# A change to a kernel

A Trainium2 kernel in raw Bass. Each change is traced through the code before it is run; then its result is given, and at the end why.

## The inputs

From the reference program:

~~~python
kernel_name = 'mk_xattn_ffn_d4_seqx_r4_09db22'
~~~

The reference program's inputs, by name, type and shape:

~~~text
x: float32 [4, 512, 256]
ctx_1024: float32 [4, 64, 256]
L0_xattn_Wq: float32 [256, 256]
L0_xattn_bq: float32 [256]
L0_xattn_Wkv: float32 [256, 512]
L0_xattn_bkv: float32 [512]
L0_xattn_Wo: float32 [256, 256]
L0_xattn_bo: float32 [256]
L0_ffn_router_w: float32 [256, 8]
L0_ffn_gate_proj: float32 [8, 256, 704]
L0_ffn_up_proj: float32 [8, 256, 704]
L0_ffn_down_proj: float32 [8, 704, 256]
L1_xattn_fm_w: float32 [16, 16]
L1_xattn_fm_b: float32 [16]
L1_xattn_fc_w: float32 [256, 512]
L1_xattn_fc_b: float32 [256]
L1_ffn_w_ln1: float32 [256]
L1_ffn_w_ln2: float32 [256]
L1_ffn_W_kvd: float32 [256, 64]
L1_ffn_W_qd: float32 [256, 64]
L1_ffn_W_ku: float32 [64, 128]
L1_ffn_W_qu: float32 [64, 128]
L1_ffn_W_vu: float32 [64, 256]
L1_ffn_W_ropeq: float32 [64, 128]
L1_ffn_W_ropek: float32 [256, 128]
L1_ffn_W_o: float32 [256, 256]
L1_ffn_Wg_s: float32 [256, 256]
L1_ffn_Wu_s: float32 [256, 256]
L1_ffn_Wd_s: float32 [256, 256]
L1_ffn_Wg_r: float32 [7, 256, 256]
L1_ffn_Wu_r: float32 [7, 256, 256]
L1_ffn_Wd_r: float32 [7, 256, 256]
L1_ffn_W_router: float32 [256, 7]
L1_ffn_routing_bias: float32 [7]
L2_ffn_w_gate: float32 [704, 256]
L2_ffn_w_up: float32 [704, 256]
L2_ffn_w_down: float32 [256, 704]
L3_xattn_w_q: float32 [256, 256]
L3_xattn_b_q: float32 [256]
L3_xattn_w_k: float32 [256, 256]
L3_xattn_b_k: float32 [256]
L3_xattn_w_v: float32 [256, 256]
L3_xattn_b_v: float32 [256]
L3_xattn_w_o: float32 [256, 256]
L3_xattn_b_o: float32 [256]
L3_ffn_Wg: float32 [256, 8]
L3_ffn_W1: float32 [8, 256, 512]
L3_ffn_W2: float32 [8, 256, 512]
L3_ffn_W3: float32 [8, 512, 256]
~~~

## The kernel

This version passes the check below. Parts that the changes do not touch are left out, as marked.

~~~python
from contextlib import ExitStack
import numpy as np
import concourse.bass as bass
from concourse import mybir
ALU = mybir.AluOpType
ACT = mybir.ActivationFunctionType
F32 = mybir.dt.float32
BF16 = mybir.dt.bfloat16
I32 = mybir.dt.int32
U32 = mybir.dt.uint32
AX_X = mybir.AxisListType.X
P = 128
B, S, D = 4, 512, 256
T = B * S // P
TB = S // P
KC = D // P
L = 64
H, HD = 16, 16
HC = H // KC
# ... lines 20 to 22 left out
NE = 8
TOP = 2
LN_EPS, RMS_EPS, L2_EPS = 1e-5, 1e-5, 1e-12
# ... lines 26 to 31 left out
def _constants():
    p = np.arange(P)
    parts = {
# ... lines 35 to 45 left out
        "tiles": np.tile(np.arange(T), (P, 1)),
        "place": p[:, None],
        "iota64": np.tile(np.arange(L), (P, 1)),
# ... lines 49 to 63 left out
class Semaphores:
# ... lines 65 to 71 left out
    def __call__(self, name):
        self.made.append(self.nc.alloc_semaphore(f"{self.tag}_{name}"))
        return self.made[-1]
def bcast(ap, axis, n):
    ap = ap.unsqueeze(axis)
    shape = list(ap.shape)
    shape[axis] = n
    return ap.broadcast_to(shape)
# ... lines 80 to 83 left out
def build(nc, ctx, ins, out):
    def sb(name, shape, dt=F32):
        return ctx.enter_context(nc.sbuf_tensor(name, shape, dt))
    consts = sb("consts", [P, ins["consts"].shape[1]])
    def const(k):
        return consts[:, CONST[k][0]:CONST[k][1]]
    ident, ones = const("ident"), const("ones")
    x = sb("x", [P, T, D])
    inner = sb("inner", [P, T, D])
    xn = sb("xn", [P, T, D])
    xnT = sb("xnT", [P, KC, T * P])
    ctx_tok = sb("ctx_tok", [L, B, D])
# ... lines 96 to 149 left out
    with ExitStack() as st:
        sem = Semaphores(nc, st, "p")
        loaded, zeroed, tr_done, tr_copied, prep = (sem(n) for n in (
            "loaded", "zeroed", "tr", "trc", "prep"))
        tp = st.enter_context(nc.psum_tensor("ctx_tp", [P, KC, B * L], F32))
# ... lines 155 to 158 left out
            def _(sp):
                sp.dma_start(consts[:], ins["consts"]).then_inc(loaded, 16)
                sp.dma_start(x[:], ins["x"].rearrange("b (t p) d -> p (b t) d", p=P)).then_inc(loaded, 16)
                sp.dma_start(ctx_load[:], ins["ctx_1024"].rearrange("b l d -> (b l) d")
                             .rearrange("(k p) d -> p k d", p=P)).then_inc(loaded, 16)
                sp.dma_start(ctx_tok[:], ins["ctx_1024"].rearrange("b l d -> l b d")).then_inc(loaded, 16)
                sp.dma_start(w.fmb_row[:], ins["L1_xattn_fm_b"].partition_broadcast(P)).then_inc(loaded, 16)
                for dst, src in loads:
                    sp.dma_start(dst, src).then_inc(loaded, 16)
            @block.gpsimd
            def _(pool):
                pool.wait_ge(zeroed, 1)
                for h in range(HC):
                    pool.dma_start(w.fm[h * HD:(h + 1) * HD, h * HD:(h + 1) * HD],
                                   ins["L1_xattn_fm_wT"]).then_inc(diag, 16)
                    pool.dma_start(w.fmb[h * HD:(h + 1) * HD, :],
                                   ins["L1_xattn_fm_b"].rearrange("(p a) -> p a", a=1)).then_inc(diag, 16)
                pool.wait_ge(diag, 32 * HC)
            @block.vector
            def _(dve):
                nc.vector.memset(w.fm[:], 0.0).then_inc(zeroed, 1)
                dve.wait_ge(loaded, 16 * n_first)
                nc.vector.tensor_copy(ident_h[:], ident).then_inc(prep, 1)
                nc.vector.tensor_copy(causal_h[:], const("causal")).then_inc(prep, 1)
                nc.vector.tensor_copy(before_h[:], const("before")).then_inc(prep, 1)
                nc.vector.tensor_copy(ones_h[:], ones).then_inc(prep, 1)
                dve.wait_ge(diag, 32 * HC)
                nc.vector.tensor_scalar(w.fmb_neg[:], w.fmb[:], -1.0, None, ALU.mult).then_inc(prep, 1)
                dve.wait_ge(tr_done, 1)
                nc.vector.tensor_copy(ctxT[:].rearrange("p k b l -> p k (b l)"), tp[:]).then_inc(prep, 1)
                for k in range(KC):
                    nc.vector.tensor_copy(ctxT2[:, k], bcast(tp[:, k, :].rearrange("p (b l) -> p b l", b=B), 2, 2))\
                        .then_inc(prep, 1)
            @block.tensor
            def _(pe):
                pe.wait_ge(loaded, 16 * n_first)
                for t in range(B * L // P):
                    for k in range(KC):
                        last = nc.tensor.transpose(tp[:, k, t * P:(t + 1) * P], ctx_load[:, t, k * P:(k + 1) * P], ident)
                last.then_inc(tr_done, 1)
    def normalise(tag, x, xn, rms_weight=None, router=None, stats=None, stats_of_xn=None):
        with ExitStack() as st:
            sem = Semaphores(nc, st, tag)
            tmp = lambda n, s: st.enter_context(nc.sbuf_tensor(f"{tag}_{n}", s, F32))
            stats_done, step, rooted, xn_ready, turned, copied = (sem(n) for n in (
# ... lines 204 to 206 left out
            m2, root, rstd = tmp("m2", [P, T]), tmp("root", [P, T]), tmp("rstd", [P, T])
            tp = [st.enter_context(nc.psum_tensor(f"{tag}_tp{j}", [P, KC, P], F32)) for j in range(4)]
# ... lines 209 to 252 left out
                def _(act):
                    act.preload_act_table(ACT.Sqrt)
                    act.wait_ge(step, 8 if rms_weight is None else 9)
                    nc.scalar.activation(root[:], var[:], ACT.Sqrt).then_inc(rooted, 1)
                    for t in range(T if stats_of_xn is None else 0):
                        act.wait_ge(turned, t + 1)
                        nc.scalar.copy(xnT[:, :, t * P:(t + 1) * P], tp[t % 4][:]).then_inc(copied, 1)
# ... lines 260 to 279 left out
    def cross_attention(tag, wq, wk, wv, wo, bq, bk, bv, bo, features=False):
# ... lines 281 to 284 left out
        with ExitStack() as st:
            sem = Semaphores(nc, st, tag)
            tmp = lambda n, s: st.enter_context(nc.sbuf_tensor(f"{tag}_{n}", s, F32))
            ps = lambda n, s: st.enter_context(nc.psum_tensor(f"{tag}_{n}", s, F32))
            kd = tmp("kd", [P, B, SG, KC, HC, L])
            vd = tmp("vd", [P, B, PAIRS, 2, VD])
            sc = [ps(f"sc{j}", [P, KC, HC * L]) for j in range(2)]
# ... lines 292 to 321 left out
                def _(act):
                    if features:
                        act.wait_ge(k_made, 1)
                        for s in range(SG):
                            nc.scalar.activation(kT[:, s].rearrange("p c b l -> p c (b l)"), qb[:], ACT.Exp,
                                                 bias=(w.fmb, w.fmb_neg)[s][:, 0:1], scale=(1.0, -1.0)[s])\
                                .then_inc(k_done, 1)
                        for b in range(B):
                            act.wait_ge(v_done, b + 1)
                            for s in range(SG):
                                nc.scalar.activation(vt[:, b, :, s * HD:(s + 1) * HD],
                                                     vz[:, b, :].rearrange("p (h d) -> p h d", d=HD), ACT.Exp,
                                                     scale=(1.0, -1.0)[s]).then_inc(v_exp, 1)
                @block.gpsimd
                def _(pool):
                    nc.gpsimd.tensor_tensor(x[:], x[:], bcast(bo[:], 1, T), ALU.add)
# ... lines 338 to 379 left out
            q_made, q_done, sc_made, max_done, less_done, exp_done, sum_done, rec_done, pt_made, pt_half, o_made, \
                o_done, ot_made, ot_done, y_made, added = (sem(n) for n in (
# ... lines 382 to 513 left out
                    def add(t):
                        dve.wait_ge(y_made, t + 1)
                        nc.vector.tensor_tensor(x[:, t, :], yb[:], x[:, t, :], ALU.add).then_inc(added, 1)
# ... lines 517 to 544 left out
    def latent_attention(tag, x):
# ... lines 546 to 548 left out
        with ExitStack() as st:
            sem = Semaphores(nc, st, tag)
            tmp = lambda n, s: st.enter_context(nc.sbuf_tensor(f"{tag}_{n}", s, F32))
            ps = lambda n, s: st.enter_context(nc.psum_tensor(f"{tag}_{n}", s, F32))
# ... lines 553 to 567 left out
                def _(pool):
                    for t in (qa, qr, ka, kx, kr):
                        nc.gpsimd.memset(t[:], 0.0).then_inc(laid, 1)
                    nc.gpsimd.memset(va[:], 1.0).then_inc(laid, 1)
                @block.vector
                def _(dve):
                    heads = lambda m: m.rearrange("p (c h d) -> p c h d", c=KC, d=HH)
                    dve.wait_ge(laid, 6)
                    nc.vector.tensor_copy(qa[:, :, :, 0:HH], heads(w.qu[:]))
                    nc.vector.tensor_copy(qa[:, :, :, HH:HD], heads(w.ropeq[:]))
                    nc.vector.tensor_copy(ka[:, :, :, 0:HH], heads(w.ku[:]))
                    q = HH // 2
                    nc.vector.tensor_scalar(qr[:, :, :, HH:HH + q], heads(w.ropeq[:])[:, :, :, q:HH], -1.0, None, ALU.mult)
                    nc.vector.tensor_copy(qr[:, :, :, HH + q:HD], heads(w.ropeq[:])[:, :, :, 0:q])
                    for k in range(KC):
                        rk = heads(w.ropek[:, k, :])
                        nc.vector.tensor_copy(kx[:, k, :, :, HH:HD], rk)
                        nc.vector.tensor_scalar(kr[:, k, :, :, HH:HH + q], rk[:, :, :, q:HH], -1.0, None, ALU.mult)
                        nc.vector.tensor_copy(kr[:, k, :, :, HH + q:HD], rk[:, :, :, 0:q])
            with ExitStack() as s2:
                sem2 = Semaphores(nc, s2, f"{tag}p")
                ps2 = lambda n, s: s2.enter_context(nc.psum_tensor(f"{tag}p_{n}", s, F32))
# ... lines 590 to 603 left out
                with nc.Block() as block:
# ... lines 605 to 641 left out
                    def _(act):
                        with act.Fori(0, B) as b:
                            for n in range(2):
                                act.wait_ge(lat_made, b * 2 + n + 1)
                                nc.scalar.copy(lat[n][:], lp[n][:]).then_inc(lat_done, 1)
                            act.wait_ge(v_made, b + 1)
                            nc.scalar.copy(va[:, bass.ts(b, TB), :, 0:HD].rearrange("p t h d -> p (t h) d"),
                                           vp[:].rearrange("p t (h d) -> p (t h) d", d=HD)).then_inc(v_done, 1)
                    @block.vector
                    def _(dve):
                        for free in (k_done, q_done, *split_done):
                            dve.sem_inc(free, 1)
                        def rotate(o):
                            dve.wait_ge(ka_made, o + 1)
                            dve.wait_ge(k_done, o + 1)
                            nc.vector.tensor_tensor(t1[0], pa[0][:], const("cos"), ALU.mult).then_inc(cos_k, 1)
                            dve.wait_ge(kr_made, o + 1)
                            nc.vector.tensor_tensor(t2[0], pr_[0][:], const("sin"), ALU.mult).then_inc(sin_k, 1)
                            dve.wait_ge(qa_made, o + 1)
                            dve.wait_ge(q_done, o + 1)
                            nc.vector.tensor_tensor(t1[1], pa[1][:], const("cos"), ALU.mult).then_inc(cos_q, 1)
                            dve.wait_ge(qr_made, o + 1)
                            nc.vector.tensor_tensor(t2[1], pr_[1][:], const("sin"), ALU.mult).then_inc(sin_q, 1)
# ... lines 665 to 692 left out
                    def _(pool):
                        with pool.Fori(0, B * KC) as o:
                            for n, (both, done) in enumerate(((sin_k, k_done), (sin_q, q_done))):
                                pool.wait_ge(both, o + 2)
                                pool.wait_ge(split_done[n], o + 1)
                                nc.gpsimd.tensor_tensor(whole[n], t1[n], t2[n], ALU.add).then_inc(done, 1)
                    @block.sync
                    def _(sp):
                        for n in range(2):
                            for j in range(2):
                                sp.sem_inc(stored[n][j], 16)
# ... lines 704 to 718 left out
            with ExitStack() as s2:
                sem2 = Semaphores(nc, s2, f"{tag}a")
                ps2 = lambda n, s: s2.enter_context(nc.psum_tensor(f"{tag}a_{n}", s, F32))
# ... lines 722 to 725 left out
                sc = [ps2(f"sc{q}", [P, S]) for q in range(TB)]
                tp = [ps2(f"tp{n}", [P, TB, P]) for n in range(3)]
# ... lines 728 to 730 left out
                sc_made, max_done, exp_done, t_made, t_copied, o_made, rec_done, y_done = (sem2(n) for n in (
                    "sc", "max", "exp", "t", "tc", "o", "rec", "y"))
                HEADS = B * H
                with nc.Block() as block:
                    @block.sync
                    def _(sp):
                        for o in range(2, B * KC):
                            sp.wait_ge(sc_made, (o - 1) * HC * TB)
                            sp.wait_ge(stack_in, o * STACKED)
                            load_stacks(sp, o)
                    @block.vector
                    def _(dve):
                        def maxima(n):
                            for m, q in enumerate(reversed(range(TB))):
                                dve.wait_ge(sc_made, n * TB + m + 1)
                                nc.vector.tensor_reduce(nm[:, q:q + 1], sc[q][:, 0:(q + 1) * P], AX_X, ALU.max,
                                                        negate=True).then_inc(max_done, 1)
                        def copy(n):
                            dve.wait_ge(t_made, n * 3 + 2)
                            nc.vector.tensor_copy(pT[:, 4:7, :], tp[1][:, 0:3, :]).then_inc(t_copied, 1)
                        def divide(n):
                            dve.wait_ge(o_made, n + 1)
                            nc.vector.reciprocal(rc[:], ob[:, :, HD]).then_inc(rec_done, 1)
                            dve.wait_ge(rec_done, n + 1)
                            nc.vector.tensor_tensor(
                                y[:, bass.ts(within(n >> 4, B), TB), :].rearrange("p t (h d) -> p t h d", d=HD)[:, :, n & 15, :],
                                ob[:, :, 0:HD], bcast(rc[:], 2, HD), ALU.mult).then_inc(y_done, 1)
# ... lines 758 to 765 left out
                    def _(act):
                        act.preload_act_table(ACT.Exp)
                        with act.Fori(0, HEADS) as n:
                            for m, q in enumerate(reversed(range(TB))):
                                act.wait_ge(max_done, n * TB + m + 1)
                                nc.scalar.activation(pr[:, q, 0:(q + 1) * P], sc[q][:, 0:(q + 1) * P], ACT.Exp,
                                                     bias=nm[:, q:q + 1]).then_inc(exp_done, 1)
                            for g in (0, 2):
                                act.wait_ge(t_made, n * 3 + g + 1)
                                k = len(GROUPS[g])
                                nc.scalar.copy(pT[:, 4 * g:4 * g + k, :] if g < 2 else pT[:, 7:10, :], tp[g][:, 0:k, :])\
                                    .then_inc(t_copied, 1)
                    @block.tensor
                    def _(pe):
# ... lines 780 to 788 left out
                        def turn(n):
                            for g, blocks in enumerate(GROUPS):
                                pe.wait_ge(exp_done, n * TB + (1, 2, 4)[g])
# ... lines 792 to 815 left out
    def project_tokens(tag, y, wo, x):
        with ExitStack() as st:
            sem = Semaphores(nc, st, tag)
            yT = [st.enter_context(nc.sbuf_tensor(f"{tag}_yT{j}", [P, KC, P], F32)) for j in range(2)]
            tp = [st.enter_context(nc.psum_tensor(f"{tag}_tp{j}", [P, KC, P], F32)) for j in range(2)]
            op = [st.enter_context(nc.psum_tensor(f"{tag}_op{j}", [P, D], F32)) for j in range(2)]
            turned, copied, made, added = sem("turned"), sem("copied"), sem("made"), sem("added")
            with nc.Block() as block:
                @block.tensor
                def _(pe):
# ... lines 826 to 832 left out
                    for t in range(T):
# ... lines 834 to 836 left out
                        if t >= 2:
                            pe.wait_ge(added, t - 1)
# ... lines 839 to 843 left out
                def _(act):
                    for t in range(T):
                        act.wait_ge(turned, t + 1)
                        if t >= 2:
                            act.wait_ge(made, t - 1)
                        nc.scalar.copy(yT[t % 2][:], tp[t % 2][:]).then_inc(copied, 1)
                @block.vector
                def _(dve):
                    for t in range(T):
                        dve.wait_ge(made, t + 1)
                        nc.vector.tensor_tensor(x[:, t, :], op[t % 2][:], x[:, t, :], ALU.add).then_inc(added, 1)
                        if t:
                            dve.wait_ge(added, t)
                            nc.vector.bn_stats(st6[:, t - 1, :], x[:, t - 1, :])
                    dve.wait_ge(added, T)
                    nc.vector.bn_stats(st6[:, T - 1, :], x[:, T - 1, :])
    def experts(tag, layer, x, wr, w_gate, w_up, w_down, F, rms_weight=None, shared=False, bias=None, outer=None,
# ... lines 861 to 865 left out
        with ExitStack() as st:
            tmp = lambda n, s, dt=F32: st.enter_context(nc.sbuf_tensor(f"{tag}_{n}", s, dt))
# ... lines 868 to 877 left out
            with ExitStack() as s2:
                sem = Semaphores(nc, s2, tag)
                got = s2.enter_context(nc.sbuf_tensor(f"{tag}_got", [P, RING, D], F32))
                shr = s2.enter_context(nc.sbuf_tensor(f"{tag}_shr", [P, T, D], F32)) if shared else None
                used, shr_got = sem("used"), sem("shr")
# ... lines 883 to 887 left out
                        def _(pe):
                            beside.turn(pe)
                        @block.scalar
                        def _(act):
                            beside.copy(act)
                    @block.gpsimd
                    def _(pool):
                        if beside is not None:
                            beside.clear(pool)
                        for n in range(T * TOP):
                            if n >= RING:
                                pool.wait_ge(used, n - RING + 1 + (1 if shared else 0))
                            pool.indirect_dma_start(got[:, n % RING, :], None, y_slots[0:NB * P, :], bass.IndirectOffsetOnAxis(
                                ap=slot[n % TOP][:, n // TOP:n // TOP + 1], axis=0)).then_inc(rows_got[n % RING], 16)
                    @block.sync
                    def _(sp):
                        if beside is not None:
                            beside.load(sp)
                        if shared:
                            sp.dma_start(shr[:], y_slots[0:NS * P, :].rearrange("(t p) d -> p t d", p=P)).then_inc(shr_got, 16)
# ... lines 908 to 927 left out
    def route(tag, lp, E, NS, wt, slot, owner, token, bias, x, outer):
        NB = NS + ROUTED
        with ExitStack() as st:
            sem = Semaphores(nc, st, f"{tag}r")
            tmp = lambda n, s, dt=F32: st.enter_context(nc.sbuf_tensor(f"{tag}r_{n}", s, dt))
            ps = lambda n, s: st.enter_context(nc.psum_tensor(f"{tag}r_{n}", s, F32))
            lg, lb = tmp("lg", [P, T, NE]), tmp("lb", [P, T, NE])
            m8, i8, i8f = tmp("m8", [P, T, 8]), tmp("i8", [P, T, 8], U32), tmp("i8f", [P, T, 8])
            oh = [tmp(f"oh{k}", [P, T, NE]) for k in range(TOP)]
# ... lines 937 to 950 left out
            sent, hot, token_made = sem("sent"), sem("hot"), sem("token")
            lg_done, prob_done, max_done, idx_done, step, ranked, counted, weighed = (sem(n) for n in (
                "lgd", "prob", "max", "idx", "step", "rank", "count", "wt"))
            with nc.Block() as block:
                @block.tensor
                def _(pe):
# ... lines 957 to 965 left out
                    pe.wait_ge(hot, 3 * TOP)
# ... lines 967 to 972 left out
                def _(sp):
                    sp.dma_start(x_rows.rearrange("(t p) d -> p t d", p=P), xn[:]).then_inc(sent, 16)
                    sp.wait_ge(sent, 16)
                @block.gpsimd
                def _(pool):
                    if outer is not None:
                        nc.gpsimd.tensor_tensor(outer[:], outer[:], x[:], ALU.add)
                @block.scalar
                def _(act):
                    if bias is not None:
                        act.wait_ge(lg_done, 2)
                        nc.scalar.activation(lg[:, :, 0:E], lb[:, :, 0:E], ACT.Sigmoid).then_inc(prob_done, 1)
                    else:
                        act.wait_ge(weighed, 1)
                        for k in range(TOP):
                            nc.scalar.activation(wt[k][:], diff[:], ACT.Sigmoid, scale=(1.0, -1.0)[k]).then_inc(weighed, 1)
                @block.vector
                def _(dve):
                    if E < NE:
                        nc.vector.memset(lg[:], NEG).then_inc(lg_done, 1)
                    if bias is not None:
                        nc.vector.tensor_tensor(lb[:, :, 0:E], lp[:, :, 0:E], bcast(bias[:], 1, T), ALU.add).then_inc(lg_done, 1)
# ... lines 995 to 998 left out
                    for t in range(T):
                        nc.vector.max(m8[:, t, :], lg[:, t, :]).then_inc(max_done, 1)
                    for t in range(T):
                        dve.wait_ge(max_done, t + 1)
                        nc.vector.max_index(i8[:, t, :], m8[:, t, :], lg[:, t, :]).then_inc(idx_done, 1)
                    dve.wait_ge(idx_done, T)
                    nc.vector.tensor_copy(i8f[:], i8[:]).then_inc(step, 1)
                    dve.wait_ge(step, 1)
                    for k in range(TOP):
                        nc.vector.tensor_tensor(oh[k][:], bcast(i8f[:, :, k], 2, NE), bcast(const("iota8"), 1, T),
                                                ALU.is_equal).then_inc(step, 1)
                    dve.wait_ge(step, 3)
                    nc.vector.tensor_tensor(both[:], oh[0][:], oh[1][:], ALU.add).then_inc(step, 1)
                    if bias is None:
                        nc.vector.tensor_tensor(diff[:], m8[:, :, 0], m8[:, :, 1], ALU.subtract).then_inc(weighed, 1)
                    else:
                        nc.vector.tensor_tensor(diff[:], m8[:, :, 0], m8[:, :, 1], ALU.add).then_inc(weighed, 1)
                        dve.wait_ge(weighed, 1)
                        nc.vector.reciprocal(tot[:], diff[:]).then_inc(weighed, 1)
# ... lines 1018 to 1023 left out
                    nc.vector.tensor_tensor(over[:], bcast(cnt[:], 2, T), bcast(const("full"), 1, NE), ALU.is_gt).then_inc(step, 1)
                    dve.wait_ge(step, 6)
                    nc.vector.tensor_reduce(nb[:], over[:], AX_X, ALU.add).then_inc(step, 1)
# ... lines 1027 to 1030 left out
                    nc.vector.tensor_reduce(first[:], part[:], AX_X, ALU.add).then_inc(step, 1)
# ... lines 1032 to 1041 left out
                    for k in range(TOP):
                        nc.vector.tensor_tensor(pick[k][:], oh[k][:], base[:], ALU.mult).then_inc(step, 1)
                    nc.vector.tensor_tensor(past[:, 0:NB, 0:E - 1], bcast(const("iotab")[:, 0:NB], 2, E - 1),
                                            bcast(first[:, 1:E], 1, NB), ALU.is_ge).then_inc(step, 1)
                    dve.wait_ge(step, 13)
                    for k in range(TOP):
                        nc.vector.tensor_reduce(sf[k][:], pick[k][:], AX_X, ALU.add).then_inc(step, 1)
                    dve.wait_ge(step, 14)
                    nc.vector.tensor_reduce(own[:, 0:NB], past[:, 0:NB, 0:E - 1], AX_X, ALU.add).then_inc(step, 1)
# ... lines 1051 to 1067 left out
                    if NS:
                        nc.vector.memset(owner[:, 0:NS], E)
                        nc.vector.tensor_scalar(token[:, 0:NS], const("full"), const("place"), None, ALU.add)
                    dve.wait_ge(step, 28)
                    for k in range(TOP):
                        nc.vector.tensor_tensor(at_hot[k][:], bcast(at[k][:], 2, ROUTED), bcast(const("iotab")[:, NS:NB], 1, T),
                                                ALU.is_equal).then_inc(step, 1)
                    for k in range(TOP):
                        nc.vector.tensor_tensor(place_hot[k][:], bcast(place[k][:], 2, P), bcast(const("iota128"), 1, T),
                                                ALU.is_equal).then_inc(hot, 1)
                    dve.wait_ge(step, 30)
                    for k in range(TOP):
                        nc.vector.tensor_tensor(numbers[k][:, :, 0, :], at_hot[k][:], bcast(const("tiles"), 2, ROUTED), ALU.mult)\
                            .then_inc(hot, 1)
                        nc.vector.tensor_scalar(numbers[k][:, :, 1, :], at_hot[k][:], const("place"), None, ALU.mult)\
                            .then_inc(hot, 1)
# ... lines 1084 to 1090 left out
    def blocks(tag, w_gate, w_up, w_down, F, NB, experts_n, owner, token):
# ... lines 1092 to 1094 left out
        PIECES = [(slice(0, P), slice(0, FULL))] + ([(slice(0, F % P), slice(FULL, FC))] if F % P else [])
        with ExitStack() as st:
            sem = Semaphores(nc, st, f"{tag}b")
            tmp = lambda n, s: st.enter_context(nc.sbuf_tensor(f"{tag}b_{n}", s, F32))
            ps = lambda n, s: st.enter_context(nc.psum_tensor(f"{tag}b_{n}", s, F32))
# ... lines 1100 to 1105 left out
            gp, up = ps("gp", [P, -(-FC // 4) * 4, P]), ps("up", [P, -(-FC // 4) * 4, P])
            xp, yp = ps("xp", [P, KC, P]), ps("yp", [P, D])
            index = [st.enter_context(nc.sbuf_tensor(f"{tag}b_index{j}", [P, 1], U32)) for j in range(2)]
            index_ready = sem("index")
            gu_in, d_in = ([sem(f"{n}{j}") for j in range(2)] for n in ("guin", "din"))
# ... lines 1111 to 1113 left out
            x_turned, x_copied, gate_made, up_made, sg_done, h_done, y_made, y_copied = (
                sem(n) for n in ("xt", "xc", "gate", "up", "sg", "h", "ymade", "yc"))
            DN = 16 if F % P == 0 else 32
            with nc.Block() as block:
                @block.sync
                def _(sp):
                    def expert(n):
                        return sp.value_load(owner[0:1, bass.ds(n, 1)], min_val=0, max_val=experts_n - 1)
# ... lines 1122 to 1137 left out
                    for used in (x_turned, up_made, y_made):
                        sp.sem_inc(used, 1)
# ... lines 1140 to 1144 left out
                    with sp.Fori(0, (NB - 3) // 2) as i:
# ... lines 1146 to 1149 left out
                def _(pool):
                    def pick(n, j):
                        nc.gpsimd.tensor_copy(index[j][:], token[:, bass.ds(n, 1)]).then_inc(index_ready, 1)
                    def fetch(j):
                        pool.indirect_dma_start(xb[j][:], None, x_rows, bass.IndirectOffsetOnAxis(ap=index[j][:], axis=0))\
# ... lines 1155 to 1164 left out
                    pool.sem_inc(y_copied, 1)
# ... lines 1166 to 1171 left out
                    with pool.Fori(0, (NB - 5) // 2) as i:
# ... lines 1173 to 1180 left out
                def _(pe):
                    def turn_rows(n, j, count):
                        pe.wait_ge(rows_in[j], 16 * before[j] + 16 * count)
                        for k in range(KC):
                            last = nc.tensor.transpose(xp[:, k, :], xb[j][:, k * P:(k + 1) * P], ident)
# ... lines 1186 to 1202 left out
                    def down(n, j, count):
# ... lines 1204 to 1206 left out
                        for f in range(FC):
                            last = nc.tensor.matmul(yp[:], hT[j][0:FW[f], f, :], wd[j][0:FW[f], f, :], start=(f == 0),
# ... lines 1209 to 1222 left out
                    with pe.Fori(0, NB // 2 - 1) as i:
# ... lines 1224 to 1227 left out
                def _(act):
                    def silu(n):
                        act.wait_ge(gate_made, n + 1)
                        if positive(n):
                            act.wait_ge(h_done, n)
                        for rows, chunks in PIECES:
                            last = nc.scalar.activation(sg[rows, chunks, :], gp[rows, chunks, :], ACT.Silu)
                        last.then_inc(sg_done, 1)
                    act.preload_act_table(ACT.Silu)
                    silu(0)
                    with act.Fori(1, NB) as n:
                        silu(n)
                @block.vector
                def _(dve):
                    def copy_rows(n, j):
                        dve.wait_ge(x_turned, n + 2)
                        nc.vector.tensor_copy(xT[j][:], xp[:]).then_inc(x_copied, 1)
                    def hidden(n, j):
                        dve.wait_ge(sg_done, n + 1)
                        dve.wait_ge(up_made, n + 2)
                        for rows, chunks in PIECES:
                            last = nc.vector.tensor_tensor(hT[j][rows, chunks, :], up[rows, chunks, :], sg[rows, chunks, :],
                                                           ALU.mult)
                        last.then_inc(h_done, 1)
                    def copy_out(n, j, count):
                        dve.wait_ge(y_made, n + 2)
                        if positive(count):
                            dve.wait_ge(rows_out[j], 16 * before[j] + 16 * count)
                        nc.vector.tensor_copy(yb[j][:], yp[:]).then_inc(y_copied, 1)
                    copy_rows(0, 0)
                    copy_rows(1, 1)
                    hidden(0, 0)
                    def body(i, last_block=False):
                        for j in (1, 0):
                            n = i * 2 + 2 - j
                            if not (last_block and j == 0):
                                copy_rows(n + 1, 1 - j)
                            hidden(n, j)
                            copy_out(n - 1, 1 - j, i)
                    body(0)
                    with dve.Fori(1, NB // 2 - 1) as i:
                        body(i)
                    body(NB // 2 - 1, last_block=True)
                    copy_out(NB - 1, 0, NB // 2)
    def nearest_context(tag):
        with ExitStack() as st:
# ... lines 1274 to 1374 stand in the diff
    SIXTH_UP = float(np.nextafter(np.nextafter(np.float32(SIXTH), np.float32(1.0)), np.float32(1.0)))
    QUANT_STEPS = 9
    def quantise(dve, jobs, done, base):
        J = len(jobs)
        v3 = lambda ap: ap.rearrange("p (b i) -> p b i", i=FP4_BLOCK)
        parts = []
        for dst, src, n, (am, sc, rc, a, mg), result, free in jobs:
            nb = n // FP4_BLOCK
            parts.append((am[:, 0:nb], sc[:, 0:nb], rc[:, 0:nb], a[:, 0:n], mg[:, 0:n], v3(src), v3(dst), result, free))
        def after(j, step):
            dve.wait_ge(done, base + J * (step - 1) + j + 1)
        for am, sc, rc, a, mg, src, dst, result, free in parts:
            nc.vector.tensor_reduce(am, src, AX_X, ALU.max, apply_absolute_value=True).then_inc(done, 1)
        for j, (am, sc, rc, a, mg, src, dst, result, free) in enumerate(parts):
            after(j, 1)
            nc.vector.tensor_scalar(rc, am, SIXTH_UP, 1e-12, ALU.mult, ALU.max).then_inc(done, 1)
        for am, sc, rc, a, mg, src, dst, result, free in parts:
            nc.vector.tensor_scalar(sc, am, SIXTH, 1e-12, ALU.mult, ALU.max).then_inc(done, 1)
        for j, (am, sc, rc, a, mg, src, dst, result, free) in enumerate(parts):
            after(j, 2)
            nc.vector.reciprocal(rc, rc).then_inc(done, 1)
        for j, (am, sc, rc, a, mg, src, dst, result, free) in enumerate(parts):
            after(j, 4)
            nc.vector.tensor_tensor(v3(a), src, bcast(rc, 2, FP4_BLOCK), ALU.mult).then_inc(done, 1)
        for j, (am, sc, rc, a, mg, src, dst, result, free) in enumerate(parts):
            after(j, 5)
            nc.vector.tensor_scalar(mg.bitcast(U32), a.bitcast(U32), EXPONENT, None, ALU.bitwise_and).then_inc(done, 1)
        for j, (am, sc, rc, a, mg, src, dst, result, free) in enumerate(parts):
            after(j, 6)
            nc.vector.tensor_scalar(mg, mg, 1.0, HALVES_OF_ONE, ALU.max, ALU.mult).then_inc(done, 1)
        for j, (am, sc, rc, a, mg, src, dst, result, free) in enumerate(parts):
            after(j, 7)
            nc.vector.tensor_tensor(a, a, mg, ALU.add).then_inc(done, 1)
        for j, (am, sc, rc, a, mg, src, dst, result, free) in enumerate(parts):
            after(j, 8)
            nc.vector.tensor_tensor(a, a, mg, ALU.subtract).then_inc(done, 1)
        for j, (am, sc, rc, a, mg, src, dst, result, free) in enumerate(parts):
# ... lines 1412 to 1414 left out
            nc.vector.tensor_tensor(dst, v3(a), bcast(sc, 2, FP4_BLOCK), ALU.mult).then_inc(result, 1)
    def quantise_buffers(tmp, n):
        return [tmp(f"q{n}_{k}", [P, n if k > 2 else n // FP4_BLOCK]) for k in range(5)]
    class Fp4Weights:
# ... lines 1419 to 1423 left out
        def begin(self, st):
            sem = Semaphores(nc, st, self.tag)
            tmp = lambda n, s: st.enter_context(nc.sbuf_tensor(f"{self.tag}_{n}", s, F32))
            self.rows = [tmp("rows_gate", [P, self.FC, D]), tmp("rows_up", [P, self.FC, D]), tmp("rows_down", [P, KC, self.F])]
            self.bufs = quantise_buffers(tmp, self.FC * D)
            self.tp = [st.enter_context(nc.psum_tensor(f"{self.tag}_tp{k}", [P, 512], F32)) for k in range(2)]
            self.cleared, self.loaded, self.steps, self.quantised, self.turned, self.copied = (
                sem(n) for n in ("clr", "ld", "q", "qd", "t", "tc"))
# ... lines 1432 to 1456 left out
        def turn(self, pe):
            for n, (m, parts, dst) in enumerate(self.jobs):
# ... lines 1459 to 1462 left out
                for r, c in parts:
                    if m < 2:
                        last = nc.tensor.transpose(self.tp[n % 2][:, at:at + self.FW[r]],
                                                   self.rows[m][0:self.FW[r], r, c * P:(c + 1) * P],
                                                   ident[0:self.FW[r], 0:self.FW[r]])
                        at += self.FW[r]
                    else:
                        last = nc.tensor.transpose(self.tp[n % 2][0:self.FW[c], at:at + P],
                                                   self.rows[m][:, r, c * P:c * P + self.FW[c]], ident)
                        at += P
                last.then_inc(self.turned, 1)
        def copy(self, act):
            for n, (m, parts, dst) in enumerate(self.jobs):
                act.wait_ge(self.turned, n + 1)
                nc.scalar.copy(dst, self.tp[n % 2][0:dst.shape[0], 0:dst.shape[1]]).then_inc(self.copied, 1)
    def fp4_feed_forward(tag, F, weights):
# ... lines 1479 to 1481 left out
        with ExitStack() as st:
            sem = Semaphores(nc, st, tag)
            tmp = lambda n, s: st.enter_context(nc.sbuf_tensor(f"{tag}_{n}", s, F32))
            ps = lambda n, s: st.enter_context(nc.psum_tensor(f"{tag}_{n}", s, F32))
# ... lines 1486 to 1488 left out
            gp, up = ([ps(f"{n}{k}", [P, FH]) for k in range(HALVES)] for n in ("gp", "up"))
            hp = [ps(f"hp{k}", [P, 4, P]) for k in range(2)]
            xp, yp = ps("xp", [P, KC, P]), ps("yp", [P, D])
            groups = [list(range(g, min(g + 4, FC))) for g in range(0, FC, 4)]
            NG = len(groups)
            x_steps, h_steps, both_steps, x_quant, x_turned, x_copied, gate_made, up_made, sg_done, h_done, h_quant, \
                h_turned, h_copied, y_made, added = (sem(n) for n in (
                    "xs", "hs", "bs", "xq", "xt", "xc", "gate", "up", "sg", "h", "hq", "ht", "hc", "y", "added"))
            with nc.Block() as block:
                @block.vector
                def _(dve):
                    def rows_job(n):
                        return (xq[:], xn[:, n, :], D, x_bufs, x_quant, (x_turned, n) if positive(n) else None)
# ... lines 1502 to 1511 left out
                    def add(n):
                        dve.wait_ge(y_made, n + 2)
                        nc.vector.tensor_tensor(x[:, n, :], yp[:], x[:, n, :], ALU.add).then_inc(added, 1)
# ... lines 1515 to 1518 left out
                    with dve.Fori(1, T - 2) as n:
# ... lines 1520 to 1528 left out
                def _(act):
                    def copy_rows(n):
# ... lines 1531 to 1533 left out
                        nc.scalar.copy(xT[:], xp[:]).then_inc(x_copied, 1)
# ... lines 1535 to 1541 left out
                    def copy_hidden(n):
                        act.wait_ge(y_made, n + 1)
                        for g, chunks in enumerate(groups):
                            act.wait_ge(h_turned, n * NG + g + 1)
                            full = [f for f in chunks if FW[f] == P]
                            last = nc.scalar.copy(hT[:, full[0]:full[-1] + 1, :], hp[g][:, 0:len(full), :])
                            for f in chunks:
                                if FW[f] < P:
                                    last = nc.scalar.copy(hT[0:FW[f], f, :], hp[g][0:FW[f], f % 4, :])
                            last.then_inc(h_copied, 1)
                    act.preload_act_table(ACT.Silu)
# ... lines 1553 to 1555 left out
                    with act.Fori(1, T - 1) as n:
# ... lines 1557 to 1563 left out
                def _(pe):
                    def turn_rows(n):
# ... lines 1566 to 1568 left out
                        for k in range(KC):
                            last = nc.tensor.transpose(xp[:, k, :], xq[:, k * P:(k + 1) * P], ident)
# ... lines 1571 to 1587 left out
                    def down(n):
                        pe.wait_ge(added, n + 1)
# ... lines 1590 to 1595 left out
                    pe.sem_inc(added, 1)
                    pe.sem_inc(y_made, 1)
# ... lines 1598 to 1631 left out
            def _(sp):
                sp.dma_start(out.rearrange("b (t p) d -> p (b t) d", p=P), x[:]).then_inc(stored, 16)
                sp.wait_ge(stored, 16)
# ... lines 1635 to 1660 left out
~~~

## The check

Each version is built for the chip and then run in the instruction-level simulator with its race detector on. The run must end, and the outputs must be finite and agree with the reference within bounds. A version can fail by a data race, a semaphore race, a deadlock, NaN or inf, wrong values, a read of memory that it has not written, or a refusal by the build. The simulator fills memory that was never written with NaN and refuses most reads of bytes that still belong to an earlier tile.

## Change 1, to the kernel above

~~~diff
--- before.py
+++ after.py
@@ -1274,101 +1274,110 @@
             sem = Semaphores(nc, st, tag)
             tmp = lambda n, s, dt=F32: st.enter_context(nc.sbuf_tensor(f"{tag}_{n}", s, dt))
             ps = lambda n, s: st.enter_context(nc.psum_tensor(f"{tag}_{n}", s, F32))
-            sq, sqc = tmp("sq", [P, T, D]), tmp("sqc", [L, B, D])
+            sq, sqc = tmp("sq", [P, 2, D]), tmp("sqc", [L, B, D])
             ss, rt, ri = tmp("ss", [P, T]), tmp("rt", [P, T]), tmp("ri", [P, T])
             ssc, rtc, ric = tmp("ssc", [L, B]), tmp("rtc", [L, B]), tmp("ric", [L, B])
             cn, cnT = tmp("cn", [L, B, D]), tmp("cnT", [P, KC, B, L])
-            xs, sim = ([tmp(f"{n}{j}", s) for j in range(2)] for n, s in (("xs", [P, KC, P]), ("sim", [P, L])))
-            m8, i8, i8f = [tmp(f"m8{j}", [P, 8]) for j in range(2)], [tmp(f"i8{j}", [P, 8], U32) for j in range(2)], \
-                [tmp(f"if{j}", [P, 8]) for j in range(2)]
-            oh, ohT = [tmp(f"oh{j}", [P, L]) for j in range(2)], [tmp(f"ohT{j}", [L, P]) for j in range(2)]
-            sp_, tp_, yp = ([ps(f"{n}{j}", s) for j in range(2)] for n, s in
-                            (("sp", [P, L]), ("tp", [L, P]), ("yp", [P, D])))
-            cp = ps("cp", [P, KC, B, L])
-            squared, summed, rooted, ready, c_turned, c_copied, staged, sim_made, scaled, max_done, idx_done, num_done, \
-                hot, hot_turned, hot_copied, picked = (sem(n) for n in (
-                    "sq", "sum", "root", "ready", "ct", "cc", "st", "sim", "sc", "max", "idx", "num", "hot", "ht", "hc", "p"))
-            added = [sem(f"added{j}") for j in range(2)]
+            sim, m8 = tmp("sim", [P, T, L]), tmp("m8", [P, T, 8])
+            i8, i8f = tmp("i8", [P, T, 8], U32), tmp("i8f", [P, T])
+            oh, ohT = tmp("oh", [P, T, L]), [tmp(f"ohT{b}", [L, TB, P]) for b in range(B)]
+            cp, sp_ = ps("cp", [P, KC, B, L]), ps("sp", [P, T, L])
+            tp = [ps(f"tp{j}", [L, TB, P]) for j in range(2)]
+            yp = [ps(f"yp{j}", [P, 2, D]) for j in range(2)]
+            squared, summed, rooted, step, c_turned, c_copied, sim_made, scaled, max_done, idx_done, num_done, \
+                hot, hot_turned, hot_copied, picked, added = (sem(n) for n in (
+                    "sq", "sum", "root", "step", "ct", "cc", "sim", "sc", "max", "idx", "num", "hot", "ht", "hc", "p", "added"))
             with nc.Block() as block:
-                @block.gpsimd
-                def _(pool):
-                    nc.gpsimd.tensor_tensor(sqc[:], ctx_tok[:], ctx_tok[:], ALU.mult).then_inc(squared, 1)
                 @block.scalar
                 def _(act):
-                    act.wait_ge(summed, 2)
+                    act.preload_act_table(ACT.Sqrt)
+                    act.wait_ge(summed, 1)
+                    nc.scalar.activation(rtc[:], ssc[:], ACT.Sqrt).then_inc(rooted, 1)
+                    for t in range(T):
+                        if t >= 2:
+                            act.wait_ge(squared, t - 1)
+                        nc.scalar.activation(sq[:, t % 2, :], xn[:, t, :], ACT.Square, accum_out=ss[:, t:t + 1])\
+                            .then_inc(squared, 1)
+                        if t == TB:
+                            act.wait_ge(c_turned, 1)
+                            nc.scalar.copy(cnT[:], cp[:]).then_inc(c_copied, 1)
+                    act.wait_ge(squared, T)
                     nc.scalar.activation(rt[:], ss[:], ACT.Sqrt).then_inc(rooted, 1)
-                    nc.scalar.activation(rtc[:], ssc[:], ACT.Sqrt).then_inc(rooted, 1)
-                    act.wait_ge(c_turned, 1)
-                    nc.scalar.copy(cnT[:], cp[:]).then_inc(c_copied, 1)
-                    for j in range(2):
-                        act.sem_inc(added[j], 1)
-                    with act.Fori(0, T // 2) as i:
-                        for j in range(2):
-                            act.wait_ge(added[j], i + 1)
-                            nc.scalar.copy(xs[j][:], xnT[:, :, bass.ts(i * 2 + j, P)]).then_inc(staged, 1)
-                        for j in range(2):
-                            act.wait_ge(hot_turned, i * 2 + j + 1)
-                            nc.scalar.copy(ohT[j][:], tp_[j][:]).then_inc(hot_copied, 1)
+                    for b in range(B):
+                        act.wait_ge(hot_turned, b + 1)
+                        nc.scalar.copy(ohT[b][:], tp[b % 2][:]).then_inc(hot_copied, 1)
                 @block.vector
                 def _(dve):
-                    nc.vector.tensor_tensor(sq[:], xn[:], xn[:], ALU.mult).then_inc(squared, 1)
-                    dve.wait_ge(squared, 2)
-                    nc.vector.tensor_reduce(ss[:], sq[:], AX_X, ALU.add).then_inc(summed, 1)
+                    for b in range(B):
+                        nc.vector.tensor_tensor(sqc[:, b, :], ctx_tok[:, b, :], ctx_tok[:, b, :], ALU.mult).then_inc(step, 1)
+                    dve.wait_ge(step, B)
                     nc.vector.tensor_reduce(ssc[:], sqc[:], AX_X, ALU.add).then_inc(summed, 1)
+                    dve.wait_ge(rooted, 1)
+                    nc.vector.tensor_scalar(rtc[:], rtc[:], L2_EPS, None, ALU.max).then_inc(step, 1)
+                    dve.wait_ge(step, B + 1)
+                    nc.vector.reciprocal(ric[:], rtc[:]).then_inc(step, 1)
+                    dve.wait_ge(step, B + 2)
+                    nc.vector.tensor_tensor(cn[:], ctx_tok[:], bcast(ric[:], 2, D), ALU.mult).then_inc(step, 1)
                     dve.wait_ge(rooted, 2)
-                    nc.vector.tensor_scalar(rt[:], rt[:], L2_EPS, None, ALU.max).then_inc(ready, 1)
-                    nc.vector.tensor_scalar(rtc[:], rtc[:], L2_EPS, None, ALU.max).then_inc(ready, 1)
-                    dve.wait_ge(ready, 2)
-                    nc.vector.reciprocal(ri[:], rt[:]).then_inc(ready, 1)
-                    nc.vector.reciprocal(ric[:], rtc[:]).then_inc(ready, 1)
-                    dve.wait_ge(ready, 4)
-                    nc.vector.tensor_tensor(cn[:], ctx_tok[:], bcast(ric[:], 2, D), ALU.mult).then_inc(ready, 1)
-                    with dve.Fori(0, T // 2) as i:
-                        for j in range(2):
-                            t = i * 2 + j
-                            dve.wait_ge(sim_made, t + 1)
-                            nc.vector.tensor_scalar(sim[j][:], sp_[j][:], ri[:, bass.ds(t, 1)], None, ALU.mult).then_inc(scaled, 1)
-                            dve.wait_ge(ready, 5)
-                            dve.wait_ge(scaled, t + 1)
-                            nc.vector.max(m8[j][:], sim[j][:]).then_inc(max_done, 1)
-                            dve.wait_ge(ready, 5)
+                    nc.vector.tensor_scalar(rt[:], rt[:], L2_EPS, None, ALU.max).then_inc(step, 1)
+                    dve.wait_ge(step, B + 4)
+                    nc.vector.reciprocal(ri[:], rt[:]).then_inc(step, 1)
+                    dve.wait_ge(step, B + 5)
+                    def add(b):
+                        for n in range(2):
+                            g = b * 2 + n
+                            dve.wait_ge(picked, g + 1)
+                            nc.vector.tensor_tensor(x[:, g * 2:g * 2 + 2, :], yp[g % 2][:], x[:, g * 2:g * 2 + 2, :],
+                                                    ALU.add).then_inc(added, 1)
+                    for b in range(B):
+                        tiles = slice(b * TB, (b + 1) * TB)
+                        dve.wait_ge(sim_made, b + 1)
+                        nc.vector.tensor_tensor(sim[:, tiles, :], sp_[:, tiles, :], bcast(ri[:, tiles], 2, L), ALU.mult)\
+                            .then_inc(scaled, 1)
+                        dve.wait_ge(scaled, b + 1)
+                        for t in range(b * TB, (b + 1) * TB):
+                            nc.vector.max(m8[:, t, :], sim[:, t, :]).then_inc(max_done, 1)
+                        for t in range(b * TB, (b + 1) * TB):
                             dve.wait_ge(max_done, t + 1)
-                            nc.vector.max_index(i8[j][:], m8[j][:], sim[j][:]).then_inc(idx_done, 1)
-                            dve.wait_ge(idx_done, t + 1)
-                            nc.vector.tensor_copy(i8f[j][:], i8[j][:]).then_inc(num_done, 1)
-                            dve.wait_ge(num_done, t + 1)
-                            nc.vector.tensor_scalar(oh[j][:], const("iota64"), i8f[j][:, 0:1], None, ALU.is_equal)\
-                                .then_inc(hot, 1)
-                        for j in range(2):
-                            dve.wait_ge(picked, i * 2 + j + 1)
-                            nc.vector.tensor_tensor(x[:, i * 2 + j, :], yp[j][:], x[:, i * 2 + j, :], ALU.add)\
-                                .then_inc(added[j], 1)
+                            nc.vector.max_index(i8[:, t, :], m8[:, t, :], sim[:, t, :]).then_inc(idx_done, 1)
+                        dve.wait_ge(idx_done, (b + 1) * TB)
+                        nc.vector.tensor_copy(i8f[:, tiles], i8[:, tiles, 0]).then_inc(num_done, 1)
+                        dve.wait_ge(num_done, b + 1)
+                        nc.vector.tensor_tensor(oh[:, tiles, :], bcast(const("iota64"), 1, TB), bcast(i8f[:, tiles], 2, L),
+                                                ALU.is_equal).then_inc(hot, 1)
+                        if b:
+                            add(b - 1)
+                    add(B - 1)
                 @block.tensor
                 def _(pe):
-                    pe.wait_ge(ready, 5)
+                    pe.wait_ge(step, B + 3)
                     for b in range(B):
                         for k in range(KC):
                             last = nc.tensor.transpose(cp[:, k, b, :], cn[:, b, k * P:(k + 1) * P], ident[0:L, 0:L])
                     last.then_inc(c_turned, 1)
                     pe.wait_ge(c_copied, 1)
-                    with pe.Fori(0, B) as b:
-                        with pe.Fori(0, TB // 2) as p2:
-                            i = b * (TB // 2) + p2
+                    for b in range(B):
+                        for t in range(b * TB, (b + 1) * TB):
+                            for k in range(KC):
+                                last = nc.tensor.matmul(sp_[:, t, :], xnT[:, k, t * P:(t + 1) * P], cnT[:, k, b, :],
+                                                        start=(k == 0), stop=(k == KC - 1))
+                        last.then_inc(sim_made, 1)
+                    for b in range(B):
+                        pe.wait_ge(hot, b + 1)
+                        if b >= 2:
+                            pe.wait_ge(hot_copied, b - 1)
+                        for t in range(TB):
+                            last = nc.tensor.transpose(tp[b % 2][:, t, :], oh[:, b * TB + t, :], ident)
+                        last.then_inc(hot_turned, 1)
+                        pe.wait_ge(hot_copied, b + 1)
+                        for n in range(2):
+                            g = b * 2 + n
+                            if g >= 2:
+                                pe.wait_ge(added, g - 1)
                             for j in range(2):
-                                pe.wait_ge(staged, i * 2 + j + 1)
-                                for k in range(KC):
-                                    last = nc.tensor.matmul(sp_[j][:], xs[j][:, k, :], cnT[:, k, b, :], start=(k == 0),
-                                                            stop=(k == KC - 1))
-                                last.then_inc(sim_made, 1)
-                            for j in range(2):
-                                pe.wait_ge(c_copied, 1)
-                                pe.wait_ge(hot, i * 2 + j + 1)
-                                nc.tensor.transpose(tp_[j][:], oh[j][:], ident).then_inc(hot_turned, 1)
-                            for j in range(2):
-                                pe.wait_ge(c_copied, 1)
-                                pe.wait_ge(hot_copied, i * 2 + j + 1)
-                                nc.tensor.matmul(yp[j][:], ohT[j][:], ctx_tok[:, b, :], start=True, stop=True)\
-                                    .then_inc(picked, 1)
+                                last = nc.tensor.matmul(yp[g % 2][:, j, :], ohT[b][:, n * 2 + j, :], ctx_tok[:, b, :],
+                                                        start=True, stop=True)
+                            last.then_inc(picked, 1)
     HALVES_OF_ONE = 1.5 * 2.0 ** 22
     EXPONENT = 0x7F800000
     SIXTH = float(np.float32(1.0) / np.float32(6.0))
~~~

### Trace

1. Hunks in order.
 - Buffers: `sq` shrinks to [P,2,D]. `xs` goes, and the paired `sim`/`m8`/`i8`/`oh` become whole [P,T,..] buffers. `ohT` becomes four [L,TB,P] buffers.
 - PSUM: `cp`, one `sp_` [P,T,L], two `tp` [L,TB,P], two `yp` [P,2,D].
 - Semaphores: `ready` becomes `step`, `staged` goes, `added` becomes one semaphore.
 - gpsimd: the block that squared the context is removed.
 - scalar: preload of Sqrt, `rtc` root first, 16 Square activations with `accum_out`, `cnT` copy at t == 4, then `rt` root, then four `ohT` copies.
 - vector: `sqc` in four parts, context chain, then token chain, then a loop per batch with `add(b-1)` delayed.
 - tensor: unrolled; all similarities first, then per batch turning and picking.

2. Space. `cp` is 2*4*64*4 = 2048 bytes, one bank. `sp_` is 16*64*4 = 4096 bytes, two banks. Each `tp` is 4*128*4 = 2048 and each `yp` 2*256*4 = 2048, one bank each. The sum is 7 of 8 banks. A single [P,64] output at `sp_[:, t, :]` covers 256 bytes and never straddles a bank. In SBUF, `sq` loses 14 KiB and `xs` 2 KiB, while `sim` and `oh` grow to 4 KiB each and the `ohT` set to 8 KiB, so the total does not grow.

3. Context chain. DVE makes 4 increments of `step` with `sqc[:, b, :]`, waits `step` >= 4, then reduces into `ssc` and raises `summed` to 1. ACT waits `summed` >= 1 and writes `rtc`, `rooted` = 1. DVE: max on `rtc` gives step 5, `wait_ge(step, B + 1)` is 5, reciprocal gives 6, wait 6, `cn` gives 7. PE waits `B + 3` = 7. Every increment of `step` comes from DVE, whose queue the Trainium skill calls strict FIFO, and each dependent link carries a wait. The former pool producer of `sqc` left with its `squared` increment, and the new writer is named here.

4. Does ACT's wait inside the Square loop close a cycle? At t = 4 it waits `c_turned` >= 1. That needs step 7, which needs only `rooted` = 1, issued before the loop. DVE then stops at `rooted` >= 2, which needs ACT to finish the loop. PE is not blocked by DVE at that point. It turns `cn`, ACT copies `cnT`, and squares 5..15 follow. No cycle.

5. Square loop slots. t = 0, 1 write slots 0, 1. t = 2 waits `squared` >= 1, so slot 0 has finished; t = 15 waits >= 14, so t = 13 has finished. `accum_out=ss[:, t:t+1]` writes a separate column each time. The Trainium skill says the accumulator output sums the results along the free dimension. `act.wait_ge(squared, T)` = 16 stands before the root reads `ss`. Every column 0..15 is written before it is read. Square is among the cheap functions, and the skill says the compiler places a needed table load, so a missing table is not a concern.

6. Token scale. `rooted` = 2; max on `rt` is step 8, wait `B + 4` = 8; reciprocal is 9, wait `B + 5` = 9. `ri` is complete before its broadcast read. The scale is positive and constant along a row, so it cannot move the argmax.

7. Similarities. For b = 0, tiles 0..3: `xnT[:, k, t * P:(t + 1) * P]` against `cnT[:, k, 0, :]`, output [128,64], with start at k = 0 and stop at k = 1. Groups follow each other in one bank. A later start clears the bank's bits, but no earlier group is still open, and data is not cleared. `sim_made` reaches 4 after tile 15. No slot is reused, so the removed `staged`/`added` waits have nothing left to protect here.

8. Suspicion: DVE reads `sp_[:, 0:4, :]` after `sim_made` >= 1, while PE may already write tiles 4..7. Both lie in the first 2 KiB bank, on the same quadrants. The bytes are disjoint, but the Trainium skill states that TensorE writing and VectorE reading one bank and quadrant together raise a collision. No semaphore makes PE's b = 1 matmuls finish before DVE's b = 0 read. So the order is not formal.

9. Does it overlap in time? After the `cnT` copy PE has 32 small matmuls. ACT meanwhile has 11 Squares of 256, about 400 ns each by the skill's 186 + 0.833N form, or roughly 4.4 us. Then come the root, the max and the reciprocal on DVE before `sp_` is touched. The first bank needs 16 matmuls of N = 64. Even if fp32 took four passes at the cold clock, at about 213 ns each, that is about 3.4 us, so the first bank is written before the first read. The read for b = 2 comes after two batches of max, max_index, copies and a delayed add, and the second bank needs at most some 7 us in all. Actual overlap is unlikely, though a detector that judges banks purely by ordering would object.

10. Batch loop, b = 0: `scaled` 1, then 4 max raise `max_done` to 4; `max_index` t waits t + 1; `idx_done` >= 4; `i8f[:, 0:4]` from `i8[:, 0:4, 0]`; `num_done` 1; `oh` as [P,4,64] from `iota64` broadcast on axis 1 and `i8f` on axis 2. Shapes agree. b = 3 uses tiles 12..15 and `idx_done` >= 16. The multiply has one PSUM input and one SBUF input, which is allowed.

11. Turning. `tp[b % 2][:, t, :]` is [64,128] from `oh` [128,64] with the full identity. b = 2 waits `hot_copied` >= 1, and the preceding batch already forced >= 2. ACT copies the whole bank only after `hot_turned` >= b + 1, which follows the batch's last transpose, so PE and ACT are ordered on each `tp` bank. `ohT[b]` has its own buffer.

12. Picking. g = 0, 1 need no wait; g = 2 waits `added` >= 1, and g = 7 waits >= 6, the add of g = 5 that held the same bank. DVE's add g waits `picked` >= g + 1. Delayed adds: PE at b = 1 needs `hot` = 2, which DVE issues before `add(0)`, and `add(0)` needs only picks 1 and 2. The tail `add(3)` needs picks 7, 8, and those need `added` 5 and 6, made by `add(2)`. No deadlock. Rows g*2 + j equal b*4 + n*2 + j, the tiles of `ohT[b][:, n*2+j, :]`.

13. Weighing. Counts, shapes, initial writes and slots all close. The riskiest new access is the DVE read of `sp_` beside PE's later tiles in the same bank (step 8). Its bytes are disjoint, and `dve.wait_ge(step, B + 5)` behind all sixteen Squares keeps the two apart in time. A pass is the forecast, and a bank race is the main alternative.

Verdict before the run: it passes the check (chance of passing: 68 in 100).

### Result

The version failed with a data race.

~~~text
PsumBankConflict: PSUM bank conflict (core 0): DVE READ(c2_sp) and the earlier PE WRITE(c2_sp) both use PSUM bank 1, partitions 0-31, and nothing orders them: the earlier instruction is PE instruction #5170 and engine DVE is only synchronized with PE instructions through #5162.
Prior Instruction I-6245 :  PE Matmult out=[dt.float32@c2_sp_set+448:[[1024, 128], [1, 64]]] in=[dt.float32@c2_cnT_set+320:[[512, 128], [1, 64]], dt.float32@xnT_set+2944:[[4096, 128], [1, 128]]] start_tensor_calc=False stop_tensor_calc=True tile_size=(128, 128) tile_position=(0, 0)  update:S[c2_sim]++1
Current Instruction I-6127 : DVE TensorTensor wait:S[c2_sim]>=1 out=[dt.float32@c2_sim_set:[[1024, 128], [1, 256]]] in=[dt.float32@c2_sp_set:[[1024, 128], [1, 256]], dt.float32@c2_ri_set:[[16, 128], [1, 4], [0, 64]]] op=AluOpType.mult  update:S[c2_sc]++1
~~~

## Trying a fix

Step 8 found this: DVE's `c2_sp` read for b = 0 waits `c2_sim` >= 1, reached at PE #5162; #5163 to #5170 write tiles 4 to 7 (offset 448 is tile 7) in bank 1. The wait must count every batch that writes the bank.

~~~diff
--- before.py
+++ after.py
@@ -1332,5 +1332,5 @@
                     for b in range(B):
                         tiles = slice(b * TB, (b + 1) * TB)
-                        dve.wait_ge(sim_made, b + 1)
+                        dve.wait_ge(sim_made, b // 2 * 2 + 2)
                         nc.vector.tensor_tensor(sim[:, tiles, :], sp_[:, tiles, :], bcast(ri[:, tiles], 2, L), ALU.mult)\
                             .then_inc(scaled, 1)
~~~

The waits become 2, 2, 4, 4, so each read of a bank of `sp_` follows all sixteen matmuls that write it. PE issues all four batches of similarities after `c_copied` alone, before any wait on `hot` or `added`, so the larger counts close no cycle. No buffer grows. The `tp` and `yp` banks already have waits in both directions. The remaining risk is a fault behind this stop, such as the order of `accum_out` into `ss`. Chance of passing: 90 in 100.

The patched version passed the check.

The pass confirms that counting both batches of a bank orders the reads of `sp_` behind its writes; the patched version was not run on a chip. The patch cures the fault. It rules out any overlap of DVE's b = 0 chain with PE's b = 1 matmuls. The `accum_out` order named as a risk raised no error.

## Why change 1 failed

An ordering between two engines has to cover a whole PSUM bank and quadrant, not only the bytes read; the Trainium skill's PSUM page gives this rule. Before the change, `sp_[j]` was a tensor per parity, and `added[j]` with `staged` held back PE's next write to it. The checker objects to the missing order; a chip is harmed only if the accesses overlap in time, which was not measured.

The trace in hindsight. Step 8 found the exact pair and concluded "So the order is not formal". Step 9 then discharged it by an estimate of durations: "Actual overlap is unlikely". Step 13 went further and named `dve.wait_ge(step, B + 5)` as part of what "keeps the two apart in time".

That wait counts DVE's own increments, behind ACT's Squares through `rooted`. No part of that chain waits for a PE similarity matmul; the last PE event it can cover is `c_turned`, before the first of them. The assumption left untested was that likely timing can stand in for a semaphore. The stated check includes a race detector, and step 9 itself noted that one judging by ordering would object. Setting the count that `sim_made` has after tile 3 beside the size of a bank was enough to decide it before the run.

Step 7's remark that the removed waits "have nothing left to protect here" looked at byte reuse only, while the old waits also kept the two engines apart on a bank.

To carry over. When separate PSUM tiles are merged into one tensor, count how many producer increments fill each 2 KiB bank, and require the reader's wait to cover every write to that bank, in the quadrants it reads, that no semaphore holds back until after the read, not only the columns it reads. An estimate of durations does not replace a semaphore in a check with a race detector.
